# A change to a kernel

A Trainium2 kernel in raw Bass. Each change is traced through the code before it is run; then its result is given, and at the end why.

## The inputs

From the reference program:

~~~python
kernel_name = 'mk_macaron_d1_jaxref_r8_c2b3c5'
~~~

The reference program's inputs, by name, type and shape:

~~~text
L0_attn_x: float32 [16, 256, 128]
L0_attn_Wq: float32 [128, 128]
L0_attn_bq: float32 [128]
L0_attn_Wk: float32 [128, 128]
L0_attn_bk: float32 [128]
L0_attn_Wv: float32 [128, 128]
L0_attn_bv: float32 [128]
L0_attn_Wo: float32 [128, 128]
L0_attn_bo: float32 [128]
L0_ffn_w1_w: float32 [512, 128]
L0_ffn_w1_s: float32 [512]
L0_ffn_w2_w: float32 [512, 128]
L0_ffn_w2_s: float32 [512]
L0_ffn_h1_w: float32 [512, 512]
L0_ffn_h1_s: float32 [512]
L0_ffn_h2_w: float32 [512, 512]
L0_ffn_h2_s: float32 [512]
L0_ffn_w3_w: float32 [128, 512]
L0_ffn_w3_s: float32 [128]
~~~

## The kernel

This version passes the check below. Parts that the changes do not touch are left out, as marked.

~~~python
from contextlib import ExitStack
import concourse.bass as bass
from concourse import mybir
F32 = mybir.dt.float32
F32R = mybir.dt.float32r
I32 = mybir.dt.int32
ALU = mybir.AluOpType
ACT = mybir.ActivationFunctionType
AX = mybir.AxisListType
P = 128
BANKS = 8
TOK = 512
TT = TOK // P
HT = 4
SLOTS = 4
EPS = 1e-5
RSQRT_MAGIC = 0x5F3759DF
NEWTON = 3
HEADS, HD = 16, 8
PAIRS = HEADS // 2
SEQ = 256
SCALE = HD ** -0.5
# ... lines 23 to 29 stand in the diff
def macaron_kernel(nc, x, w_ffn, w_att, s12, sg, s3, bqk, bv, bo, eye, out):
    NT = x.shape[0] // P
    NB = NT // TT
    NP = NB // 2
    NBATCH = x.shape[0] // SEQ
# ... lines 35 to 41 stand in the diff
            return c.enter_context(nc.sbuf_tensor(name, shape, dt))
        def sem(name):
            return ctx.enter_context(nc.semaphore(name))
        bank = [ctx.enter_context(nc.psum_tensor(f"bank{i}", [P, 512], F32)) for i in range(BANKS)]
        X = sb("X", [P, NT, P])
        WH = sb("WH", [P, W_CHUNKS, 512], F32R)
        WL = sb("WL", [P, W_CHUNKS, 512], F32R)
        WA = sb("WA", [P, 4, P])
        S12 = sb("S12", [P, 2, HT])
        SG = sb("SG", [P, 2, HT])
# ... lines 52 to 55 left out
        BO = sb("BO", [1, P])
        EYE = sb("EYE", [P, P])
        ONES = sb("ONES", [P, 2 * SEQ])
# ... lines 59 to 64 left out
        half = sb("half", [P, 8], I32)
# ... lines 66 to 78 left out
        silu = sb("silu", [P, SLOTS, TOK], F32, ffn)
        full = sb("full", [P, SLOTS, TOK], F32, ffn)
# ... lines 81 to 83 left out
        yT = sb("yT", [P, 2, TOK], F32, ffn)
        ffn.close()
        att = ExitStack()
        QA, KA = [None] * 2, [None] * 2
# ... lines 88 to 94 stand in the diff
        o_sum = sb("o_sum", [P, 2, HEADS], F32, att)
        o_nat = sb("o_nat", [P, 2, P], F32, att)
        onT = sb("onT", [P, SEQ], F32, att)
        neg_max = sb("neg_max", [P, 2, HEADS], F32, att)
        m_parts = sb("m_parts", [HEADS, 2, SEQ], F32R, att)
        att.close()
        consts_in = sem("consts_in")
        x_in = sem("x_in")
        w_in = [sem(f"w_in{i}") for i in range(3)]
        ones_set = sem("ones_set")
        c15_set = sem("c15_set")
# ... lines 106 to 116 left out
        rstd_done = sem("rstd_done")
# ... lines 118 to 129 left out
        g_hi = sem("g_hi")
        g_lo = sem("g_lo")
        out_mm = sem("out_mm")
        y_scaled = sem("y_scaled")
# ... lines 134 to 142 stand in the diff
        k_mm = sem("k_mm")
        v_mm = sem("v_mm")
        q_hi = sem("q_hi")
        q_lo = sem("q_lo")
        k_hi = sem("k_hi")
        k_lo = sem("k_lo")
        v_set = sem("v_set")
        qk_written = sem("qk_written")
        qk_loaded = sem("qk_loaded")
        a_mm = sem("a_mm")
        max_done = sem("max_done")
        m_T = sem("m_T")
        m_hi = sem("m_hi")
        m_lo = sem("m_lo")
        m_loaded = sem("m_loaded")
        b_mm = sem("b_mm")
        exp_done = sem("exp_done")
        pv_mm = sem("pv_mm")
        o_out = sem("o_out")
# ... lines 162 to 167 left out
        att_added = sem("att_added")
        N_CONSTS = 11
        L2_LAST = HT * 2
        NORMS1 = NP + NPAIR - 1
        XN1 = NB + NPAIR
        L1_TILES = HT * 2
        HID_TILES = HT * 4
        block = ctx.enter_context(nc.Block())
# ... lines 176 to 181 stand in the diff
            eng.wait_ge(hid_mm, NP * HID_TILES - L2_LAST)
        @block.sync
        def _(sp):
            def weights(c):
                if c >= 3:
                    sp.wait_ge(w_lo, c - 2)
                sp.dma_start(raw[:, c % 3, :], w_ffn[:, c, :]).then_inc(w_in[c % 3], 16)
            def load_x(i):
                sp.dma_start(X[:, 8 * i:8 * i + 8, :], x_t[:, 8 * i:8 * i + 8, :]).then_inc(x_in, 16)
# ... lines 191 to 193 left out
            for dst, src in ((EYE[:, :], eye), (S12[:, :, :], s12), (SG[:, :, :], sg), (S3[:, :], s3),
                             (BQK[:, :], bqk), (BO[:, :], bo), (WA[:, :, :], w_att)):
                sp.dma_start(dst, src).then_inc(consts_in, 16)
            for t in range(TT):
                sp.dma_start(BV[:, t, :], bv.partition_broadcast(P)).then_inc(consts_in, 16)
            weights(2)
            for c in range(3, W_CHUNKS):
                weights(c)
# ... lines 202 to 229 stand in the diff
                    for c in range(2):
# ... lines 231 to 266 stand in the diff
            sp.wait_ge(stored, 16 * NP)
        @block.gpsimd
        def _(pool):
            pool.memset(C15[:, :], 1.5).then_inc(c15_set, 1)
            pool.memset(ONES[:, :], 1.0).then_inc(ones_set, 1)
            pool.wait_ge(c15_set, 1)
            def rsqrt_steps(n, base, width=8):
# ... lines 274 to 276 left out
                for it in range(NEWTON):
                    last = it == NEWTON - 1
                    for step in range(4):
                        if step == 0:
                            ins = pool.tensor_tensor(a, y, y, op=ALU.mult)
                        elif step == 1:
                            ins = pool.tensor_tensor(a, a, v, op=ALU.mult)
                        elif step == 2:
                            ins = pool.tensor_tensor(a, a, C15[:, 0:width], op=ALU.add)
                        else:
                            ins = pool.tensor_tensor(y, y, a, op=ALU.mult)
                        if last and step == 3:
                            ins.then_inc(rstd_done, 1)
                        else:
                            k += 1
                            ins.then_inc(newton_step, 1)
                            pool.wait_ge(newton_step, base + k)
            K = 4 * NEWTON - 1
            def norms(first, last, width):
# ... lines 296 to 308 stand in the diff
        def _(act):
# ... lines 310 to 316 stand in the diff
            def split_x(n, j):
                act.wait_ge(xT_done, n + 1)
                A.activation(x_hi[:, j, :], bank[6 + j][:, :], ACT.Copy).then_inc(xhi_done, 1)
            def layer1(n0, j, between={}):
                def hi(t):
                    act.wait_ge(h_full, n0 + t + 1)
                    A.activation(act_hi[0][:, j, t, :], silu[:, t, :], ACT.Copy).then_inc(h_hi, 1)
                for t in range(HT):
                    n = n0 + t
                    act.wait_ge(gate_mm, n + 1)
                    wait(act, h_lo, n - SLOTS + 1)
                    A.activation(silu[:, t, :], bank[t % 2][:, :], ACT.Silu,
                                 scale=S12[:, 0, t:t + 1]).then_inc(silu_done, 1)
# ... lines 330 to 334 left out
            def hidden(n0, layer, j):
                for t in range(HT):
                    n = n0 + t
                    act.wait_ge(hid_mm, n + 1)
                    act.wait_ge(g_lo, n + 1)
                    A.activation(full[:, t, :], bank[4 + t % 2][:, :], ACT.Gelu,
                                 scale=SG[:, layer, t:t + 1])
                    A.activation(act_hi[1 + layer][:, j, t, :], bank[4 + t % 2][:, :], ACT.Gelu,
                                 scale=SG[:, layer, t:t + 1]).then_inc(g_hi, 1)
            def output(n, j):
                act.wait_ge(out_mm, n + 1)
                A.activation(yT[:, j, :], bank[6 + j][:, :], ACT.Copy, scale=S3H[:, 0:1]).then_inc(y_scaled, 1)
            def x_to_sbuf(q):
                act.wait_ge(a_xT, q + 1)
# ... lines 349 to 355 stand in the diff
                A.activation(qk[:, 2, :], bank[6][:, :], ACT.Identity, bias=BQK[:, 1:2]).then_inc(k_hi, 1)
            def ffn_phase(f):
                t1, t2, nb = f * NB * HT, f * NP * HID_TILES, f * NB
                def body(i, more=True):
                    g = t2 + HID_TILES * i
# ... lines 361 to 363 left out
                    if into_att:
                        x_to_sbuf(0)
# ... lines 366 to 392 left out
                else:
                    layer1(t1, 0, {2: lambda: o_to_sbuf(NBATCH - 1)})
                    layer1(t1 + HT, 1)
                with act.Fori(0, NP - 1) as i:
                    body(i)
# ... lines 398 to 457 stand in the diff
            D = nc.vector
            D.sem_inc(g_lo, SLOTS)
            D.sem_inc(x_added, CREDIT)
            def weight_lo(c):
                dve.wait_ge(w_hi, c + 1)
                D.tensor_tensor(WL[:, c, :], raw[:, c % 3, :], WH[:, c, :].bitcast(F32), op=ALU.subtract)\
# ... lines 464 to 468 left out
            def norm_steps(n, tile0, width=8):
                def s_stats():
                    for t in range(width):
                        ins = D.bn_stats(stats[:, t, :], X[:, bass.ds(tile0 + t, 1), :])
                    ins.then_inc(stats_done, 1)
                def s_moments():
# ... lines 475 to 478 left out
                    ins.then_inc(moments_done, 1)
# ... lines 480 to 499 left out
            def low_x(n, j):
                dve.wait_ge(xhi_done, n + 1)
                D.tensor_tensor(x_lo[:, j, :], bank[6 + j][:, :], x_hi[:, j, :].bitcast(F32), op=ALU.subtract)\
                    .then_inc(xlo_done, 1)
# ... lines 504 to 533 left out
            def low_qk(q, c):
                hi, lo, b = ((q_hi, q_lo, 7), (k_hi, k_lo, 6))[c // 2]
                dve.wait_ge(hi, q + 1)
                D.scalar_tensor_tensor(out=qk[:, c + 1, :], in0=bank[b][:, :],
                                       scalar=BQK[:, c // 2:c // 2 + 1], in1=qk[:, c, :].bitcast(F32),
                                       op0=ALU.add, op1=ALU.subtract).then_inc(lo, 1)
            def set_v(q, par):
                dve.wait_ge(v_mm, q + 1)
                for t in range(TT):
                    ins = D.tensor_tensor(
                        V[par][:, t, 0:HEADS * VW].rearrange("p (h v) -> p h v", v=VW)[:, :, 0:HD],
                        bank[7][:, P * t:P * t + P].rearrange("p (h v) -> p h v", v=HD),
                        BV[:, t, :].rearrange("p (h v) -> p h v", v=HD), op=ALU.add)
                ins.then_inc(v_set, 1)
            def clear_v():
                for par in range(2):
                    D.memset(V[par][:, :, :], 0.0).then_inc(v_set, 1)
                dve.wait_ge(v_set, 2)
                for par in range(2):
                    ones_of = V[par][:, :, 0:HEADS * VW].rearrange("p t (h v) -> p t h v", v=VW)
# ... lines 554 to 566 stand in the diff
            def norm_o(b):
                for qt in range(2):
                    dve.wait_ge(o_tok, 2 * b + qt + 1)
                    D.reciprocal(o_sum[:, qt, :], o_of(qt)[:, :, HD]).then_inc(sums_inv, 1)
            def scale_o(b):
                for qt in range(2):
                    dve.wait_ge(sums_inv, 2 * b + qt + 1)
                    D.tensor_tensor(o_nat[:, qt, :].rearrange("p (h v) -> p h v", v=HD),
                                    o_of(qt)[:, :, 0:HD],
                                    o_sum[:, qt, :].unsqueeze(2).broadcast_to([P, HEADS, HD]),
                                    op=ALU.mult).then_inc(o_norm, 1)
            def add_att(b, tile0):
                dve.wait_ge(y_mm, b + 1)
                xs = X[:, bass.ds(tile0, 2), :]
                D.tensor_tensor(xs, bank[7][:, 0:SEQ].rearrange("p (t d) -> p t d", t=2), xs, op=ALU.add)\
                    .then_inc(att_added, 1)
            def ffn_phase(f):
# ... lines 584 to 619 left out
                if f == 0:
# ... lines 621 to 632 left out
                    D.tensor_scalar(S3H[:, :], S3[:, :], 0.5, None, ALU.mult).then_inc(s3_half, 1)
# ... lines 634 to 644 left out
                    D.tensor_copy(flag[:, :], bank[4][0:1, 0:1]).then_inc(flag_set, 1)
                else:
                    b = NBATCH - 1
                    layer1(t1, 0, {0: lambda: norm_o(b), 1: lambda: scale_o(b)})
                    layer1(t1 + HT, 1, {0: lambda: add_att(b, 2 * b)})
                with dve.Fori(0, NP - 1) as i:
# ... lines 651 to 692 stand in the diff
                    steps, norm = norm_steps(norm_of(q), 4 * q, 4), (norm_of(q), 4 * q, 4)
                elif not more:
# ... lines 695 to 702 stand in the diff
                att_body(2 * n, 0)
# ... lines 704 to 709 stand in the diff
            T = nc.tensor
            T.sem_inc(pv_mm, CREDIT)
            MM = T.matmul
            def split_mm(dst, w, xs, general):
# ... lines 714 to 716 left out
                for k, (a, b) in enumerate(todo):
                    ins = MM(dst, a, b, start=k == 0, stop=k == len(todo) - 1)
# ... lines 719 to 721 left out
            def layer1(n0, nblk, j, general, between={}):
                pe.wait_ge(xlo_done, nblk + 1)
                xs = [(x_hi[:, j, :], x_lo[:, j, :])]
                for t in range(HT):
                    n = n0 + t
                    wait(pe, silu_done, n - 1)
                    split_mm(bank[t % 2][:, :], [w_of(C_W1, t)], xs, general).then_inc(gate_mm, 1)
                    wait(pe, h_full, n - 1)
# ... lines 730 to 746 left out
            def transpose_x(nx, j):
# ... lines 748 to 750 left out
                ins.then_inc(xT_done, 1)
            def transpose_y(nblk, j):
                pe.wait_ge(y_scaled, nblk + 1)
                for t in range(TT):
                    ins = T.transpose(bank[6 + j][:, P * t:P * t + P], yT[:, j, P * t:P * t + P], EYE[:, :])
                ins.then_inc(y_back, 1)
            def transpose_att(q, t0):
                pe.wait_ge(xn_done, NB + q + 1)
                for t in range(TT):
                    ins = T.transpose(bank[6][:, P * t:P * t + P], xn[:, t0 + t, :], EYE[:, :])
                ins.then_inc(a_xT, 1)
            def project_q(q):
                pe.wait_ge(a_xT_sb, q + 1)
                MM(bank[7][:, :], WA[:, 0, :], xT[:, :], start=True, stop=True).then_inc(q_mm, 1)
            def project_k(q):
                pe.wait_ge(a_xT_sb, q + 1)
                MM(bank[6][:, :], WA[:, 1, :], xT[:, :], start=True, stop=True).then_inc(k_mm, 1)
            def project_v(q):
                for t in range(TT):
                    ins = MM(bank[7][:, P * t:P * t + P], xT[:, P * t:P * t + P], WA[:, 2, :],
# ... lines 771 to 810 stand in the diff
                                          EYE[:, :])
                    ins.then_inc(o_tok, 1)
            def transpose_o(b):
                pe.wait_ge(o_norm, 2 * b + 2)
                for qt in range(2):
                    ins = T.transpose(bank[6][:, P * qt:P * qt + P], o_nat[:, qt, :], EYE[:, :])
                ins.then_inc(on_T, 1)
            def project_out(b):
                pe.wait_ge(on_T_sb, b + 1)
                for qt in range(2):
                    dst = bank[7][:, P * qt:P * qt + P]
                    MM(dst, onT[:, P * qt:P * qt + P], WA[:, 3, :], start=True, stop=False)
                    ins = MM(dst, ONES[0:1, 0:P], BO[0:1, :], start=False, stop=True)
                ins.then_inc(y_mm, 1)
            def ffn_bodies(f, general):
                t1, t2, nb, nx = f * NB * HT, f * NP * HID_TILES, f * NB, f * XN1
                def body(i, more=True):
# ... lines 828 to 851 left out
                    else:
                        if into_att:
                            pe.wait_ge(q_lo, 1)
                            project_v(0)
                            pe.wait_ge(k_lo, 1)
                        else:
                            pe.wait_ge(x_added, nb + 2 * i + CREDIT)
                        output(nb + 2 * i, 0, g + 3 * HT, general)
                        if into_att:
                            pe.wait_ge(v_set, 4 + 1)
                        output(nb + 2 * i + 1, 1, g + 4 * HT, general)
                    transpose_y(nb + 2 * i, 0)
# ... lines 864 to 870 stand in the diff
                    layer1(t1, nb, 0, general,
                           {1: tokens, 2: lambda: transpose_o(b), 3: lambda: project_out(b)})
                    layer1(t1 + HT, nb + 1, 1, general)
                    pe.wait_ge(att_added, NBATCH)
                with pe.Fori(0, NP - 1) as i:
                    body(i)
                body(NP - 1, more=False)
            def ffn_phase(f, low_weights):
                if f == 0:
# ... lines 880 to 887 left out
                    MM(bank[4][0:1, 0:1], ONES[:, 0:1], lo_max[:, W_CHUNKS:W_CHUNKS + 1],
# ... lines 889 to 891 left out
                with pe.If_ne(low_weights, 0):
                    ffn_bodies(f, True)
                with pe.Else():
# ... lines 895 to 964 stand in the diff
                att_body(2 * n, 0)
# ... lines 966 to 971 stand in the diff
    import concourse.bacc as bacc
    from concourse.bass_utils import run_bass_kernel_spmd
    g = {k.removeprefix("L0_"): np.asarray(v) for k, v in inputs.items()}
    x = g["attn_x"]
    def columns(v):
# ... lines 977 to 991 stand in the diff
    }
    arrays = {k: np.ascontiguousarray(v) for k, v in arrays.items()}
    nc = bacc.Bacc("TRN2", target_bir_lowering=False, num_devices=1)
    args = {k: nc.dram_tensor(k, v.shape, F32, kind="ExternalInput").ap() for k, v in arrays.items()}
    out = nc.dram_tensor("out", arrays["x"].shape, F32, kind="ExternalOutput").ap()
    macaron_kernel(nc, out=out, **args)
    r = run_bass_kernel_spmd(nc, [arrays], core_ids=[0])
    return r.results[0]["out"].reshape(x.shape)
~~~

## The check

Each version is built for the chip and then run in the instruction-level simulator with its race detector on. The run must end, and the outputs must be finite and agree with the reference within bounds. A version can fail by a data race, a semaphore race, a deadlock, NaN or inf, wrong values, a read of memory that it has not written, or a refusal by the build. The simulator fills memory that was never written with NaN and refuses most reads of bytes that still belong to an earlier tile. The race detector takes semaphore waits and drains, with what follows from them, as order. Queue order serves between TensorE's matmuls and transposes, except in the row-tile case below; on another engine it does not order a compute instruction's write after an earlier compute instruction's read, whatever the distance. It also counts as data races, when nothing orders them, two engines on one PSUM bank and 32-partition quadrant, reads included; two matmuls from different row tiles of one tiling mode into one bank and quadrant; and two Pool instructions in which different Q7 cores both read or both write the same 16 partitions, the cores being counted from each operand's start partition. A wait on an engine's compute instruction covers its earlier compute instructions. Most reads of SBUF or PSUM bytes last written under another tensor's name are refused, padding included.

## Change 1, to the kernel above

~~~diff
--- before.py
+++ after.py
@@ -23,7 +23,9 @@
 VW = HD + 1
 VROW = 168
 UNITS = 16
-SKEW = 4
+GROUPS = 4
+SKEW = 7
+A_BANKS = (0, 1, 5) * 4 + (0, 1, 5, 1)
 CREDIT = 2
 W_CHUNKS = 11
 C_W1, C_W2, C_H1, C_H2, C_W3 = 0, 1, 2, 6, 10
@@ -35,7 +37,7 @@
     NPAIR = NBATCH // 2
     x_t = x.rearrange("(t p) d -> p t d", p=P)
     out_t = out.rearrange("(t p) d -> p t d", p=P)
-    qk_scratch = nc.dram_tensor("qk_scratch", (2, P, 4, 2 * SEQ), F32).ap()
+    qk_scratch = nc.dram_tensor("qk_scratch", (2, 2, 2, 2, HD, PAIRS, 2 * SEQ), F32).ap()
     ctx = ExitStack()
     with ctx:
         def sb(name, shape, dt=F32, c=ctx):
@@ -88,7 +90,7 @@
         qk = sb("qk", [P, 4, 2 * SEQ], F32R, att)
         V = [sb(f"V{i}", [P, TT, VROW], F32, att) for i in range(2)]
         for i in range(2):
-            KA[i] = sb(f"KA{i}", [P, HEADS, 2 * SEQ], F32R, att)
+            KA[i] = sb(f"KA{i}", [P, PAIRS, 2 * SEQ], F32R, att)
             QA[i] = sb(f"QA{i}", [P, PAIRS, 2 * SEQ], F32R, att)
         probs = sb("probs", [P, 8, 2 * SEQ], F32, att)
         oT = sb("oT", [P, 4, SEQ], F32, att)
@@ -134,9 +136,7 @@
         y_back = sem("y_back")
         x_added = sem("x_added")
         stored = sem("stored")
-        k_zero = sem("k_zero")
         pads_in = sem("pads_in")
-        qa_cleared = sem("qa_cleared")
         a_xT = sem("a_xT")
         a_xT_sb = sem("a_xT_sb")
         q_mm = sem("q_mm")
@@ -176,6 +176,15 @@
         def wait(eng, s, v):
             if not isinstance(v, int) or v > 0:
                 eng.wait_ge(s, v)
+        def a_unit(u):
+            return u // 8, u // 2 % GROUPS, u % 2
+        def b_unit(v):
+            return v // 4, v // 2 % 2, v % 2
+        def in_step(u, prev, own=True):
+            at = [(0, u - SKEW)] if own else []
+            if prev:
+                at.append((1, u - SKEW + UNITS))
+            return [(d, v) for d, v in at if 0 <= v < UNITS + 3]
         def norm_of(q):
             return NP + q - 1
         def l2_over(eng):
@@ -202,28 +211,29 @@
                 if c % 3 == 0:
                     load_x(c // 3)
             def pad(par):
-                sp.wait_ge(k_zero, par + 1)
                 for s in range(2):
                     row = 64 * s + 32
-                    sp.dma_start(KA[par][row:row + 2, s:HEADS:2, :].bitcast(F32),
-                                 ONES[0:2, :].unsqueeze(1).broadcast_to([2, PAIRS, 2 * SEQ])).then_inc(pads_in, 16)
-                    sp.dma_start(QA[par][row:row + 32, :, :].bitcast(F32),
-                                 KA[par][64:96, 0:HEADS:2, :].bitcast(F32)).then_inc(pads_in, 16)
+                    sp.dma_start(KA[par][row:row + 2, :, :].bitcast(F32),
+                                 ONES[0:2, :].unsqueeze(1).broadcast_to([2, PAIRS, 2 * SEQ]))\
+                      .then_inc(pads_in, 16)
             def write_qk(q, par):
-                for c, lo in ((0, q_lo), (2, k_lo)):
+                for w, lo in ((0, q_lo), (1, k_lo)):
                     sp.wait_ge(lo, q + 1)
-                    sp.dma_start(qk_scratch[par][:, c:c + 2, :], qk[:, c:c + 2, :].bitcast(F32))\
-                      .then_inc(qk_written, 16)
+                    for s in range(2):
+                        sp.dma_start(qk_scratch[par, w, s].rearrange("c d hp t -> (d hp) c t"),
+                                     qk[64 * s:64 * s + 64, 2 * w:2 * w + 2, :].bitcast(F32))\
+                          .then_inc(qk_written, 16)
             def load_qk(q, par):
-                sp.wait_ge(qk_written, 32 * q + 32)
-                src = qk_scratch[par].rearrange("(hp s d) c t -> s c d hp t", s=2, d=HD)
+                sp.wait_ge(qk_written, 64 * q + 64)
                 for s in range(2):
-                    for r in range(4):
-                        row = 64 * s + HD * r
-                        sp.dma_start(QA[par][row:row + HD, :, :].bitcast(F32), src[s, r % 2])\
-                          .then_inc(qk_loaded, 16)
-                        sp.dma_start(KA[par][row:row + HD, s:HEADS:2, :].bitcast(F32), src[s, 2 + r // 2])\
-                          .then_inc(qk_loaded, 16)
+                    sp.dma_start(QA[par][64 * s:64 * s + 32, :, :].bitcast(F32).rearrange("r hp t -> r (hp t)"),
+                                 qk_scratch[par, 0, s].rearrange("c d hp t -> (c d) (hp t)").unsqueeze(0)
+                                 .broadcast_to([2, 2 * HD, PAIRS * 2 * SEQ])).then_inc(qk_loaded, 16)
+                    for c in range(2):
+                        row = 64 * s + 16 * c
+                        sp.dma_start(KA[par][row:row + 16, :, :].bitcast(F32).rearrange("r hp t -> r (hp t)"),
+                                     qk_scratch[par, 1, s, c].rearrange("d hp t -> d (hp t)").unsqueeze(0)
+                                     .broadcast_to([2, HD, PAIRS * 2 * SEQ])).then_inc(qk_loaded, 16)
             def place_max(b, par, bb):
                 sp.wait_ge(m_lo, b + 1)
                 for s in range(2):
@@ -231,36 +241,29 @@
                         row = 64 * s + 32 + c
                         sp.dma_start(QA[par][row:row + 1, :, SEQ * bb:SEQ * bb + SEQ].bitcast(F32),
                                      m_parts[s:HEADS:2, c, :].bitcast(F32)).then_inc(m_loaded, 16)
+            l2_over(sp)
+            pad(0)
             write_qk(0, 0)
+            load_qk(0, 0)
             sp.wait_ge(g_lo, NP * HID_TILES + SLOTS)
-            pad(0)
-            load_qk(0, 0)
+            pad(1)
             write_qk(1, 1)
-            sp.wait_ge(out_mm, NB)
-            pad(1)
             load_qk(1, 1)
-            place_max(0, 0, 0)
-            def att_body(i, par, ahead=True, more=True):
+            def att_body(i, par, first=False, ahead=True, load=True):
+                place_max(2 * i, par, 0)
+                if not first and load:
+                    sp.wait_ge(b_mm, 2 * UNITS * i)
+                    load_qk(i + 1, 1 - par)
                 place_max(2 * i + 1, par, 1)
                 if ahead:
                     write_qk(i + 2, par)
-                if more:
-                    place_max(2 * i + 2, 1 - par, 0)
-                if ahead:
-                    sp.wait_ge(b_mm, 2 * UNITS * (i + 1))
-                    for s in range(2):
-                        row = 64 * s + 32
-                        sp.dma_start(QA[par][row:row + 2, :, :].bitcast(F32),
-                                     KA[par][row + 2:row + 4, s:HEADS:2, :].bitcast(F32))\
-                          .then_inc(qa_cleared, 16)
-                    load_qk(i + 2, par)
-            att_body(0, 0)
+            att_body(0, 0, first=True)
             att_body(1, 1)
             with sp.Fori(1, NPAIR // 2 - 1) as n:
                 att_body(2 * n, 0)
                 att_body(2 * n + 1, 1)
             att_body(NPAIR - 2, 0, ahead=False)
-            att_body(NPAIR - 1, 1, ahead=False, more=False)
+            att_body(NPAIR - 1, 1, ahead=False, load=False)
             with sp.Fori(0, NP) as i:
                 sp.wait_ge(x_added, NB + 2 * i + 2 + CREDIT)
                 sp.dma_start(out_t[:, bass.ds(8 * i, 8), :], X[:, bass.ds(8 * i, 8), :]).then_inc(stored, 16)
@@ -296,13 +299,6 @@
                 with pool.Fori(first, last) as n:
                     rsqrt_steps(n, K * n, width)
             norms(0, NP + 1, 8)
-            pool.wait_ge(rstd_done, NP + 1)
-            l2_over(pool)
-            pool.memset(KA[0][:, :, :].bitcast(F32), 0.0).then_inc(k_zero, 1)
-            pool.wait_ge(k_zero, 1)
-            pool.wait_ge(g_lo, NP * HID_TILES + SLOTS)
-            pool.memset(KA[1][:, :, :].bitcast(F32), 0.0).then_inc(k_zero, 1)
-            pool.wait_ge(k_zero, 2)
             norms(NP + 1, NORMS1, 4)
             norms(NORMS1, NORMS1 + NP, 8)
         @block.scalar
@@ -310,7 +306,6 @@
             A = nc.scalar
             A.sem_inc(g_hi, CREDIT)
             A.sem_inc(exp_done, CREDIT)
-            A.sem_inc(o_out, CREDIT)
             def weight_hi(c):
                 act.wait_ge(w_in[c % 3], 16 * (c // 3 + 1))
                 A.activation(WH[:, c, :], raw[:, c % 3, :], ACT.Copy).then_inc(w_hi, 1)
@@ -349,7 +344,7 @@
                 A.activation(xT[:, :], bank[6][:, :], ACT.Copy).then_inc(a_xT_sb, 1)
             def high_q(q):
                 act.wait_ge(q_mm, q + 1)
-                wait(act, qk_written, 32 * q)
+                wait(act, qk_written, 64 * q)
                 A.activation(qk[:, 0, :], bank[7][:, :], ACT.Identity, bias=BQK[:, 0:1]).then_inc(q_hi, 1)
             def high_k(q):
                 act.wait_ge(k_mm, q + 1)
@@ -398,60 +393,58 @@
                 body(NP - 1, more=False)
             act.wait_ge(consts_in, 16 * N_CONSTS)
             ffn_phase(0)
-            def exp_unit(b, u):
-                n = UNITS * b + u
-                act.wait_ge(b_mm, n + 1)
-                act.wait_ge(pv_mm, 4 * b + u // 4 - 2 + 1 + CREDIT)
-                A.activation(probs[:, u % 8, :], bank[2 + u % 2][:, :], ACT.Exp, scale=SCALE)\
+            def exp_unit(b, v):
+                act.wait_ge(b_mm, UNITS * b + v + 1)
+                act.wait_ge(pv_mm, GROUPS * b + v // 4 - 2 + 1 + CREDIT)
+                A.activation(probs[:, v % 8, :], bank[2 + v % 2][:, :], ACT.Exp, scale=SCALE)\
                     .then_inc(exp_done, 1)
-            def evacuate_o(b, g):
-                act.wait_ge(pv_mm, 4 * b + g + 1 + CREDIT)
-                A.activation(oT[:, g, :], bank[4 + g % 2][:, 0:SEQ], ACT.Copy).then_inc(o_out, 1)
+            def evacuate_o(b, half):
+                act.wait_ge(pv_mm, GROUPS * b + 2 * half + 2 + CREDIT)
+                A.activation(oT[:, 2 * half:2 * half + 2, :], bank[4][:, :], ACT.Copy).then_inc(o_out, 1)
             def split_max(b):
                 act.wait_ge(m_T, b + 1)
                 wait(act, m_loaded, 64 * b)
-                A.activation(m_parts[:, 0, :], bank[7][0:HEADS, 0:SEQ], ACT.Copy).then_inc(m_hi, 1)
+                A.activation(m_parts[:, 0, :], bank[6][0:HEADS, 0:SEQ], ACT.Copy).then_inc(m_hi, 1)
             def o_to_sbuf(b):
                 act.wait_ge(on_T, b + 1)
                 A.activation(onT[:, :], bank[6][:, 0:SEQ], ACT.Copy).then_inc(on_T_sb, 1)
-            def attend(b, more=True, before=True, ahead=None, last=False):
-                for u in range(UNITS + SKEW):
-                    if u == 2 and before:
-                        evacuate_o(b - 1, 3)
-                    if u == 7 and before:
+            def attend(b, prev=True, own=True, steps=UNITS, ahead=None):
+                for u in range(steps):
+                    for d, v in in_step(u, prev, own):
+                        if v < UNITS:
+                            exp_unit(b - d, v)
+                        if v == 11:
+                            evacuate_o(b - d, 0)
+                        if v == UNITS + 2:
+                            evacuate_o(b - d, 1)
+                    if u == 1 and own:
+                        split_max(b)
+                    if u == 4 and ahead is not None:
+                        x_to_sbuf(ahead)
+                    if u == 6 and ahead is not None:
+                        high_q(ahead)
+                    if u == 7 and ahead is not None:
+                        high_k(ahead)
+                    if u == SKEW + 7 and own and prev:
                         o_to_sbuf(b - 1)
-                    if u >= SKEW:
-                        v = u - SKEW
-                        exp_unit(b, v)
-                        if v >= 7 and (v - 7) % 4 == 0:
-                            evacuate_o(b, (v - 7) // 4)
-                    if ahead is not None and u == 11:
-                        x_to_sbuf(ahead)
-                    if ahead is not None and u == 13:
-                        high_q(ahead)
-                    if ahead is not None and u == 14:
-                        high_k(ahead)
-                    if last and u == 14:
-                        act.wait_ge(qk_written, 32 * NPAIR)
+                    if u == 3 and not own:
+                        act.wait_ge(qk_written, 64 * NPAIR)
                         split_x(NB, 0)
                         split_x(NB + 1, 1)
-                    if u == 18 and more:
-                        split_max(b + 1)
             x_to_sbuf(1)
             high_q(1)
             high_k(1)
-            split_max(0)
-            def att_body(i, ahead=True, more=True, first=False):
-                attend(2 * i, before=not first)
-                attend(2 * i + 1, more=more, ahead=i + 2 if ahead else None, last=not more)
+            def att_body(i, ahead=True, first=False):
+                attend(2 * i, prev=not first)
+                attend(2 * i + 1, ahead=i + 2 if ahead else None)
             att_body(0, first=True)
             att_body(1)
             with act.Fori(1, NPAIR // 2 - 1) as n:
                 att_body(2 * n)
                 att_body(2 * n + 1)
             att_body(NPAIR - 2, ahead=False)
-            att_body(NPAIR - 1, ahead=False, more=False)
-            evacuate_o(NBATCH - 1, 3)
+            att_body(NPAIR - 1, ahead=False)
+            attend(NBATCH, own=False, steps=SKEW + 3)
             ffn_phase(1)
         @block.vector
         def _(dve):
@@ -554,13 +547,13 @@
                     D.memset(ones_of[:, :, :, HD:VW], 1.0).then_inc(v_set, 1)
             def max_unit(b, u):
                 dve.wait_ge(a_mm, UNITS * b + u + 1)
-                qt, hp = u // PAIRS, u % PAIRS
-                D.tensor_reduce(neg_max[:, qt, 2 * hp:2 * hp + 2],
-                                bank[u % 2][:, :].rearrange("p (h k) -> p h k", h=2), axis=AX.X,
+                qt, j, s = a_unit(u)
+                D.tensor_reduce(neg_max[:, qt, 4 * j + s:4 * j + 4:2],
+                                bank[A_BANKS[u]][:, :].rearrange("p (h k) -> p h k", h=2), axis=AX.X,
                                 op=ALU.max, negate=True).then_inc(max_done, 1)
             def low_max(b):
                 dve.wait_ge(m_hi, b + 1)
-                D.tensor_tensor(m_parts[:, 1, :], bank[7][0:HEADS, 0:SEQ], m_parts[:, 0, :].bitcast(F32),
+                D.tensor_tensor(m_parts[:, 1, :], bank[6][0:HEADS, 0:SEQ], m_parts[:, 0, :].bitcast(F32),
                                 op=ALU.subtract).then_inc(m_lo, 1)
             def o_of(qt):
                 return bank[6 + qt][:, :].rearrange("p (h v) -> p h v", v=32)
@@ -651,42 +644,38 @@
                     body(i)
                 body(NP - 1, more=False)
             ffn_phase(0)
-            def attend(b, more=True, before=True, steps=(), norm=None, ahead=None, v_pair=None):
-                for u in range(UNITS + SKEW):
-                    if more and u < UNITS:
+            def attend(b, prev=True, prev2=True, more=True, steps=(), norm=None, ahead=None, v_pair=None):
+                for u in range(UNITS):
+                    if more:
                         max_unit(b + 1, u)
-                    if u == 2 and norm is not None:
+                    if u == 1 and prev2:
+                        add_att(b - 2, 2 * b - 4)
+                    if u == 2:
+                        low_max(b)
+                    if u == 3 and norm is not None:
                         n, tile0, width = norm
                         normalise(n, tile0, 0)
                         if width > 4:
                             normalise(n, tile0 + 4, 4)
-                    if u == 4 and before:
+                    if u == 6 and v_pair is not None:
+                        set_v(*v_pair)
+                    if u == 7 and ahead is not None:
+                        low_qk(ahead, 0)
+                    if u == 8 and ahead is not None:
+                        low_qk(ahead, 2)
+                    if u >= 7:
+                        for step in steps[u - 7:u - 6]:
+                            step()
+                    if u == SKEW + 5 and prev:
                         norm_o(b - 1)
-                    if u == 5 and before:
+                    if u == SKEW + 6 and prev:
                         scale_o(b - 1)
-                    if u == 11 and before:
-                        add_att(b - 1, 2 * b - 2)
-                    if u >= 9:
-                        for step in steps[u - 9:u - 8]:
-                            step()
-                    if u == 14 and ahead is not None:
-                        low_qk(ahead, 0)
-                    if u == 15 and ahead is not None:
-                        low_qk(ahead, 2)
-                    if u == 14 and v_pair is not None:
-                        set_v(*v_pair)
-                    if u == 18 and more:
-                        low_max(b + 1)
-                if not more:
-                    low_x(NB, 0)
-                    low_x(NB + 1, 1)
             for u in range(UNITS):
                 max_unit(0, u)
                 if u == 5:
                     low_qk(1, 0)
                 if u == 6:
                     low_qk(1, 2)
-            low_max(0)
             def att_body(i, par, ahead=True, more=True, first=False):
                 if ahead:
                     q = i + 2
@@ -695,8 +684,9 @@
                     steps, norm = norm_steps(NORMS1, 0), (NORMS1, 0, 8)
                 else:
                     steps, norm = (), None
-                attend(2 * i, before=not first, steps=steps, v_pair=(i + 1, 1 - par) if more else None)
-                attend(2 * i + 1, more=more, norm=norm, ahead=i + 2 if ahead else None)
+                attend(2 * i, prev=not first, prev2=not first, steps=steps,
+                       v_pair=(i + 1, 1 - par) if more else None)
+                attend(2 * i + 1, prev2=not first, more=more, norm=norm, ahead=i + 2 if ahead else None)
             att_body(0, 0, first=True)
             att_body(1, 1)
             with dve.Fori(1, NPAIR // 2 - 1) as n:
@@ -704,6 +694,9 @@
                 att_body(2 * n + 1, 1)
             att_body(NPAIR - 2, 0, ahead=False)
             att_body(NPAIR - 1, 1, ahead=False, more=False)
+            add_att(NBATCH - 2, 2 * NBATCH - 4)
+            low_x(NB, 0)
+            low_x(NB + 1, 1)
             ffn_phase(1)
         @block.tensor
         def _(pe):
@@ -771,40 +764,43 @@
                              start=True, stop=True)
                 ins.then_inc(v_mm, 1)
             def max_scores(b, par, bb, u):
-                qt, hp = u // PAIRS, u % PAIRS
-                wait(pe, max_done, UNITS * b + u - 1)
-                for s in range(2):
-                    ins = MM(bank[u % 2][:, SEQ * s:SEQ * s + SEQ],
-                             QA[par][:, hp, SEQ * bb + P * qt:SEQ * bb + P * qt + P],
-                             KA[par][:, 2 * hp + s, SEQ * bb:SEQ * bb + SEQ], start=True, stop=True)
+                qt, j, s = a_unit(u)
+                ahead = next(d for d in range(1, UNITS) if A_BANKS[u - d] == A_BANKS[u])
+                wait(pe, max_done, UNITS * b + u - ahead + 1)
+                rows = slice(64 * s, 64 * s + 32)
+                for i in range(2):
+                    ins = MM(bank[A_BANKS[u]][:, SEQ * i:SEQ * i + SEQ],
+                             QA[par][rows, 2 * j + i, SEQ * bb + P * qt:SEQ * bb + P * qt + P],
+                             KA[par][rows, 2 * j + i, SEQ * bb:SEQ * bb + SEQ], start=True, stop=True)
                 ins.then_inc(a_mm, 1)
-            def scores(b, par, bb, u):
-                hp, kt = u // 2, u % 2
-                pe.wait_ge(exp_done, UNITS * b + u - 1 + CREDIT)
-                for s in range(2):
-                    ins = MM(bank[2 + u % 2][:, SEQ * s:SEQ * s + SEQ],
-                             KA[par][:, 2 * hp + s, SEQ * bb + P * kt:SEQ * bb + P * kt + P],
-                             QA[par][:, hp, SEQ * bb:SEQ * bb + SEQ], start=True, stop=True)
+            def scores(b, par, bb, v):
+                j, kt, s = b_unit(v)
+                pe.wait_ge(exp_done, UNITS * b + v - 1 + CREDIT)
+                rows = slice(64 * s, 64 * s + 34)
+                for i in range(2):
+                    ins = MM(bank[2 + v % 2][:, SEQ * i:SEQ * i + SEQ],
+                             KA[par][rows, 2 * j + i, SEQ * bb + P * kt:SEQ * bb + P * kt + P],
+                             QA[par][rows, 2 * j + i, SEQ * bb:SEQ * bb + SEQ], start=True, stop=True)
                 ins.then_inc(b_mm, 1)
-            def weigh(b, par, bb, g):
-                pe.wait_ge(exp_done, UNITS * b + 4 * g + 4 + CREDIT)
-                pe.wait_ge(o_out, 4 * b + g - 1 + CREDIT)
-                for kt in range(2):
-                    for h in range(4):
-                        col = VW * (4 * g + h)
-                        slot = (4 * g + 2 * (h // 2) + kt) % 8
-                        ins = MM(bank[4 + g % 2][32 * h:32 * h + 32, 0:SEQ],
-                                 V[par][:, 2 * bb + kt, col:col + 32],
-                                 probs[:, slot, SEQ * (h % 2):SEQ * (h % 2) + SEQ],
-                                 start=kt == 0, stop=kt == 1, tile_position=(0, 32 * h))
-                ins.then_inc(pv_mm, 1)
+            def weigh(b, par, bb, g, kt):
+                pe.wait_ge(exp_done, UNITS * b + 4 * g + 2 * kt + 2 + CREDIT)
+                if kt == 0 and g % 2 == 0:
+                    wait(pe, o_out, 2 * b + g // 2)
+                for h in range(4):
+                    col = VW * (4 * g + h)
+                    ins = MM(bank[4][32 * h:32 * h + 32, SEQ * (g % 2):SEQ * (g % 2) + SEQ],
+                             V[par][:, 2 * bb + kt, col:col + 32],
+                             probs[:, (4 * g + 2 * kt + h % 2) % 8, SEQ * (h // 2):SEQ * (h // 2) + SEQ],
+                             start=kt == 0, stop=kt == 1, tile_position=(0, 32 * h))
+                if kt == 1:
+                    ins.then_inc(pv_mm, 1)
             def max_rows(b):
                 pe.wait_ge(max_done, UNITS * b + UNITS)
                 for qt in range(2):
-                    ins = T.transpose(bank[7][0:HEADS, P * qt:P * qt + P], neg_max[:, qt, :], EYE[:, :])
+                    ins = T.transpose(bank[6][0:HEADS, P * qt:P * qt + P], neg_max[:, qt, :], EYE[:, :])
                 ins.then_inc(m_T, 1)
             def tokens_of_o(b):
-                pe.wait_ge(o_out, 4 * b + 4 + CREDIT)
+                pe.wait_ge(o_out, 2 * b + 2)
                 for qt in range(2):
                     for g in range(4):
                         ins = T.transpose(bank[6 + qt][:, P * g:P * g + P], oT[:, g, P * qt:P * qt + P],
@@ -864,7 +860,6 @@
                     transpose_y(nb + 2 * i + 1, 1)
                 if f == 1:
                     b = NBATCH - 1
-                    weigh(b, 1, 1, 3)
                     def tokens():
                         pe.wait_ge(xlo_done, NB + 2)
                         tokens_of_o(b)
@@ -895,70 +890,71 @@
                     ffn_bodies(f, False)
             low_weights = T.alloc_register("low_weights")
             ffn_phase(0, low_weights)
-            def attend(b, pair, par, bb, more=True, before=True, ahead=None, v_pair=None):
+            def attend(b, pair, par, bb, prev=True, prev2=True, own=True, more=True, steps=UNITS,
+                       ahead=None, v_pair=None):
                 npar, nbb = (par, 1) if bb == 0 else (1 - par, 0)
+                ppar, pbb = (par, 0) if bb == 1 else (1 - par, 1)
                 if more and nbb == 0:
-                    pe.wait_ge(pads_in, 64 * (npar + 1))
-                    pe.wait_ge(qk_loaded, 256 * (pair + 2))
-                    if not (isinstance(pair, int) and pair == 0):
-                        pe.wait_ge(qa_cleared, 32 * pair)
-                for u in range(UNITS + SKEW):
-                    if more and u < UNITS:
+                    pe.wait_ge(pads_in, 32 * (npar + 1))
+                    pe.wait_ge(qk_loaded, 96 * (pair + 2))
+                for u in range(steps):
+                    if more:
                         max_scores(b + 1, npar, nbb, u)
-                    if u == 1 and before:
-                        weigh(b - 1, *((1 - par, 1) if bb == 0 else (par, 0)), 3)
-                    if u == 3 and before:
-                        pe.wait_ge(m_lo, b + 1)
-                        tokens_of_o(b - 1)
-                    if u == 6 and before:
-                        transpose_o(b - 1)
-                    if u == 9 and before:
-                        project_out(b - 1)
-                    if u == 10 and ahead is not None:
-                        transpose_att(ahead, 0)
-                    if u == 12 and ahead is not None:
-                        pe.wait_ge(att_added, b)
-                        project_q(ahead)
-                    if u == 13 and ahead is not None:
-                        project_k(ahead)
-                    if u == 13 and v_pair is not None:
-                        if before:
-                            pe.wait_ge(att_added, b)
-                        project_v(v_pair)
-                    if u == 12 and not more:
-                        pe.wait_ge(att_added, b)
+                    for d, v in in_step(u, prev, own):
+                        at = (b - d, par, bb) if d == 0 else (b - d, ppar, pbb)
+                        if d == 0 and v == 0:
+                            pe.wait_ge(m_loaded, 64 * (b + 1))
+                        if v < UNITS:
+                            scores(*at, v)
+                        if v >= 4 and v % 4 == 0:
+                            weigh(*at, v // 4 - 1, 0)
+                        if v >= 6 and v % 4 == 2:
+                            weigh(*at, v // 4 - 1, 1)
+                    if u == 0 and prev2:
+                        project_out(b - 2)
+                    if u == 1 and own:
+                        if not prev2:
+                            pe.wait_ge(m_lo, b) if prev else pe.wait_ge(k_lo, 2)
+                        max_rows(b)
+                    if u == 2 and not own:
+                        pe.wait_ge(att_added, b - 1)
                         transpose_x(XN1, 0)
                         transpose_x(XN1 + 1, 1)
-                    if u == SKEW:
-                        pe.wait_ge(m_loaded, 64 * (b + 1))
-                    if u >= SKEW:
-                        v = u - SKEW
-                        scores(b, par, bb, v)
-                        if v >= 5 and (v - 5) % 4 == 0:
-                            weigh(b, par, bb, (v - 5) // 4)
-                    if u == UNITS + 1 and more:
-                        if v_pair is not None:
+                    if u == 4 and ahead is not None:
+                        pe.wait_ge(m_lo, b + 1)
+                        transpose_att(ahead, 0)
+                    if u == 5 and v_pair is not None:
+                        pe.wait_ge(att_added, b - 1) if prev2 else pe.wait_ge(q_lo, 2)
+                        project_v(v_pair)
+                    if u == 6 and ahead is not None:
+                        pe.wait_ge(att_added, b - 1) if prev2 else pe.wait_ge(v_set, 4 + 2)
+                        project_q(ahead)
+                    if u == 7 and ahead is not None:
+                        project_k(ahead)
+                    if u == SKEW + 4 and own and prev:
+                        if ahead is not None:
+                            pe.wait_ge(k_lo, ahead + 1)
+                        elif v_pair is not None:
                             pe.wait_ge(v_set, 4 + v_pair + 1)
-                        elif ahead is not None:
-                            pe.wait_ge(q_lo, ahead + 1)
                         else:
-                            pe.wait_ge(att_added, b)
-                        max_rows(b + 1)
+                            pe.wait_ge(att_added, b - 1)
+                            pe.wait_ge(m_lo, b + 1)
+                        tokens_of_o(b - 1)
+                    if u == SKEW + 7 and own and prev:
+                        transpose_o(b - 1)
             pe.wait_ge(x_added, NB + CREDIT)
             transpose_att(1, 4)
-            pe.wait_ge(pads_in, 64)
-            pe.wait_ge(qk_loaded, 256)
+            pe.wait_ge(pads_in, 32)
+            pe.wait_ge(qk_loaded, 96)
             for u in range(UNITS):
                 max_scores(0, 0, 0, u)
                 if u == 2:
                     project_q(1)
                 if u == 3:
                     project_k(1)
-            pe.wait_ge(q_lo, 2)
-            max_rows(0)
             def att_body(i, par, ahead=True, more=True, first=False):
-                attend(2 * i, i, par, 0, before=not first, v_pair=i + 1 if more else None)
-                attend(2 * i + 1, i, par, 1, more=more, ahead=i + 2 if ahead else None)
+                attend(2 * i, i, par, 0, prev=not first, prev2=not first, v_pair=i + 1 if more else None)
+                attend(2 * i + 1, i, par, 1, prev2=not first, more=more, ahead=i + 2 if ahead else None)
             att_body(0, 0, first=True)
             att_body(1, 1)
             with pe.Fori(1, NPAIR // 2 - 1) as n:
@@ -966,6 +962,7 @@
                 att_body(2 * n + 1, 1)
             att_body(NPAIR - 2, 0, ahead=False)
             att_body(NPAIR - 1, 1, ahead=False, more=False)
+            attend(NBATCH, NPAIR, 0, 0, own=False, more=False, steps=SKEW + 3)
             ffn_phase(1, low_weights)
 def kernel(**inputs):
     import numpy as np
@@ -977,15 +974,18 @@
         return v.reshape(-1, P).T
     def k_major(w):
         return w.T.reshape(-1, P, w.shape[0]).transpose(1, 0, 2)
+    def by_pair(v):
+        return np.moveaxis(v.reshape(*v.shape[:-1], PAIRS, 2, HD), -3, -1).reshape(v.shape)
     ffn = [k_major(g[n]).reshape(P, -1, 512) for n in ("ffn_w1_w", "ffn_w2_w", "ffn_h1_w", "ffn_h2_w", "ffn_w3_w")]
     arrays = {
         "x": x.reshape(-1, P),
         "w_ffn": np.concatenate(ffn, axis=1),
-        "w_att": np.stack([g["attn_" + n].T for n in ("Wq", "Wk", "Wv", "Wo")], axis=1),
+        "w_att": np.stack([by_pair(g["attn_" + n].T) for n in ("Wq", "Wk")]
+                          + [g["attn_" + n].T for n in ("Wv", "Wo")], axis=1),
         "s12": np.stack([columns(g["ffn_w1_s"]), columns(g["ffn_w2_s"])], axis=1),
         "sg": np.stack([columns(g["ffn_h1_s"]), columns(g["ffn_h2_s"])], axis=1),
         "s3": columns(g["ffn_w3_s"]),
-        "bqk": np.stack([g["attn_bq"], g["attn_bk"]], axis=1),
+        "bqk": np.stack([by_pair(g["attn_bq"]), by_pair(g["attn_bk"])], axis=1),
         "bv": g["attn_bv"],
         "bo": g["attn_bo"].reshape(1, P),
         "eye": np.eye(P, dtype=np.float32),
~~~

### Trace

1. Hunks in order.
- Constants: `SKEW = 7`, `GROUPS`, 16-entry `A_BANKS` over banks 0, 1, 5.
- `qk_scratch` reshaped; `KA` shrinks from 16 to 8 columns of 512.
- `k_zero` and `qa_cleared` removed.
- `a_unit`, `b_unit`, `in_step` added.
- SP: pads, scratch writes, loads and `place_max` rescheduled; counts now 64, 96 and 32.
- Pool: `KA` clears removed.
- ACT: `exp_unit`, `evacuate_o` by halves from bank 4, `split_max` from bank 6, new `attend`.
- DVE: `max_unit` index and bank, `low_max` from bank 6, new `attend`.
- PE: `max_scores`, `scores`, `weigh`, `max_rows`, `attend` rewritten.
- Host: `by_pair` permutes q/k columns and biases.

2. Layout. `by_pair` turns (pair, 2, d) into (2, d, pair), so qk row = 64s + 8d + hp. `write_qk` reads rows 64s..64s+63 and writes `"(d hp) c t"`: d stride 8*512, hp stride 512, mergeable. `load_qk` puts q rows as hi, lo, hi, lo (8 each) and k rows as hi, hi, lo, lo. Products are hi·hi, lo·hi, hi·lo and lo·lo, all four once. Source and destination DMA shapes differ ([2,16,4096] against [32,4096]) with equal counts; the kept `place_max` line also pairs [1,8,256] with [8,256]. Values agree.

3. Are unwritten rows read after the clears go? `max_scores` takes rows 64s..64s+31, all loaded. `scores` takes 64s..64s+33; the last two of `KA` are ones by `pad`, those of `QA` come from `place_max`, with `m_loaded >= 64*(b+1)`. Rows 34..63 are never touched. Counts: pads 2 DMAs = 32 per parity, loads 2 + 4 = 6 DMAs = 96, writes 4 DMAs = 64. All match the waits.

4. Do row tiles collide? `scores` uses bank 2+v%2 with s = v%2, so bank 2 always has rows 0 and bank 3 rows 64. In `max_scores` bank 0 sees u=0 (s=0) and u=3 (s=1): ahead=3, so u=3 waits for `max_done` 16b+1, the reduce of unit 0. u=1 wraps to index 15 (bank 1), ahead=2, waits 16b. u=0 has ahead=4, waits 16b-3, unit 12 reduced. u=2 waits 16b-1, unit 14. u=15 waits 16b+14, unit 13. Each reuse follows its reduce.

5. Head map. `a_unit` pair 2j+i, side s is head 4j+2i+s; `neg_max[:, qt, 4*j+s:4*j+4:2]` gives 4j+s and 4j+s+2. For `weigh`, h = 2i+s sits in slot 4g+2kt+h%2, half h//2, the unit `exp_unit` wrote. These agree.

6. Bank 4 and `probs`. Groups run g0 kt0, g0 kt1, g1 kt0, g1 kt1. A start in g1 clears bits of g0 only after g0 is complete, and the data stays, by the PSUM page of the Trainium skill. g=2 kt0 waits for `o_out` 2b+1; g=0 waits for 2b. `evacuate_o(b,0)` at v=11 waits for `pv_mm` of g=1, issued at v=10, so no cycle. The step u=9 case: own v=2, previous v=18; PE issues the last weigh, ACT evacuates, and own v=4 at u=11 reuses bank 4. `exp_unit` v=0 waits for 4b-1 groups, which frees slots 0 to 3. `evacuate_o` passes [P,2,256] out against [P,512] in, equal counts; the printed lines do not settle whether the builder wants equal shapes.

7. Banks 6 and 7 in `attend(b)`. `project_out(b-2)` at u=0 waits for `on_T_sb`, which frees bank 6 for `max_rows(b)`. `transpose_att` waits for `m_lo` b+1. `project_q` and `project_v` wait for `att_added` b-1. `tokens_of_o` waits for `k_lo` or `v_set`, both after `low_max` on DVE, or else for `att_added` b-1 and `m_lo` b+1. `transpose_o` waits for both `o_norm`. These close.

8. What about `neg_max`, whose reader moved? The declaration is `neg_max = sb("neg_max", [P, 2, HEADS], ...)`, where 2 is qt, so there is one copy for all batches. Formerly `max_rows(b+1)` stood at u=UNITS+1 of `attend(b)`, after which the next batch's units came. Now `max_rows(b)` is at u=1 of `attend(b)`, after units of b+1 begin.

Trace b=0 on PE:
- prologue: `max_scores(0,0..15)`, `a_mm` reaches 16.
- `attend(0)` u=0: `max_scores(1,0)`, waits `max_done` 13, `a_mm` becomes 17.
- u=1: `max_scores(1,1)`, waits `max_done` 16, `a_mm` becomes 18.
- then `pe.wait_ge(k_lo, 2)` and `max_rows(0)`, waiting for `max_done` 16, reading all of `neg_max`.

DVE: after `max_unit(0,15)`, `attend(0)` u=0 runs `max_unit(1,0)` under `dve.wait_ge(a_mm, 17)` only. It writes `neg_max[:, 0, 0:4:2]`. Nothing between makes it wait for `m_T` of batch 0; the first link on DVE behind `max_rows(0)` is the `a_mm` 19 wait of `max_unit(1,2)` at u=2, after `max_unit(1,0)` and `(1,1)`.

9. Could another wait order the pair? For read before write, `a_mm` 17 or 18 would have to come from a PE instruction after `max_rows(0)`, but both precede it. For write before read, PE would need `max_done` 17 or more before `max_rows`; its waits are 13, 16 and 16. `k_lo` 2 comes from `low_qk(1, 2)` in the DVE prologue at u=6, earlier still. Unit 2's score issue follows `max_rows`, so only units 0 and 1 are exposed.

10. Middle trip, b=6: `max_unit(7,0)` waits for `a_mm` 113, given at PE u=0; `max_rows(6)` waits for `max_done` 112. `project_out(4)` in between waits for `on_T_sb`, older. The race repeats. At b = NBATCH-1, `more=False` drops the writes, so only that trip is clean.

11. Numerically, columns 0 to 3 of qt 0 may carry the next batch's maxima; softmax cancels a shared shift, so values may well remain near the reference. The overlap of bytes and the lack of order remain regardless of values.

12. Weighing. The DVE write of `neg_max` for b+1 against the PE read for b is unordered on every schedule, first at `attend(0)`. The shape difference in `evacuate_o` is only a possible build refusal, and no other place opened. The forecast is a data race reported on `neg_max`.

Verdict before the run: it fails with a data race (chance of passing: 4 in 100).

### Result

The version failed with a semaphore race.

~~~text
SemaphoreRace: PE (I-5341) waits for semaphore $138 pads_in >= 32, which can be met by SP (I-87) (incremented it to 16), SP (I-88) (incremented it to 32) and also by SP (I-103) (incremented it to 48), SP (I-104) (incremented it to 64): on hardware the wait may pass after either.
~~~

## Trying a fix

PE's wait `pads_in >= 32` should count `pad(0)`'s two DMAs, I-87 and I-88 (16, 32). The change put `pad(1)` (I-103, I-104: 48, 64) before `write_qk(1, 1)`, whose `q_lo` wait formerly placed it after `max_unit(0, 5)`, hence after PE's wait. No wait now orders these increments after that wait or `pad(0)`'s increments. The repair can supply such order; waiting for 32 inside `pad(1)` does so directly and keeps the new schedule. Steps 8 to 10 hold a second fault: `max_unit(b + 1, 0)` waits only for `a_mm` 16b+17, given before `max_rows(b)` reads the same `neg_max`. Issuing `max_rows(b)` before the first `max_scores` of b+1, with `project_out(b - 2)` kept ahead to free bank 6, orders that read.

~~~diff
--- before.py
+++ after.py
@@ -212,4 +212,5 @@
                     load_x(c // 3)
             def pad(par):
+                wait(sp, pads_in, 32 * par)
                 for s in range(2):
                     row = 64 * s + 32
@@ -899,4 +900,10 @@
                     pe.wait_ge(qk_loaded, 96 * (pair + 2))
                 for u in range(steps):
+                    if u == 0 and prev2:
+                        project_out(b - 2)
+                    if u == 0 and own:
+                        if not prev2:
+                            pe.wait_ge(m_lo, b) if prev else pe.wait_ge(k_lo, 2)
+                        max_rows(b)
                     if more:
                         max_scores(b + 1, npar, nbb, u)
@@ -911,10 +918,4 @@
                         if v >= 6 and v % 4 == 2:
                             weigh(*at, v // 4 - 1, 1)
-                    if u == 0 and prev2:
-                        project_out(b - 2)
-                    if u == 1 and own:
-                        if not prev2:
-                            pe.wait_ge(m_lo, b) if prev else pe.wait_ge(k_lo, 2)
-                        max_rows(b)
                     if u == 2 and not own:
                         pe.wait_ge(att_added, b - 1)
~~~

The wait for 32 makes 48 and 64 follow both counted increments, for every PE wait on parity 0. `max_rows(b)` now precedes the `a_mm` count that releases `max_unit(b + 1, 0)`. Its `max_done` wait needs only units issued in the previous `attend`, so no deadlock is expected, and no space or count changes. The remaining risk is a further fault that the first message hid, most likely in SBUF ranges shared with left-out FFN lines. Chance of passing: 77 in 100.

The patched version failed with a data race.

~~~text
RaceCondition: Single-core race (core 0)
WRITE(V0) without proper synchronization with prior op READ(V0) which is PE instruction #1086, but this WRITE is only synchronized with PE instructions through #1079.
Prior Instruction I-5740 :  PE Matmult wait:S[exp_done]>=32 out=[dt.float32@bank4_set+256:[[512, 32], [1, 256]]] in=[dt.float32@probs_set+2048:[[4096, 128], [1, 256]], dt.float32@V0_set+444:[[672, 128], [1, 32]]] start_tensor_calc=True stop_tensor_calc=False tile_size=(128, 32) tile_position=(0, 0) 
Current Instruction I-2726 : DVE TensorTensor out=[dt.float32@V0_set+336:[[672, 128], [9, 16], [1, 8]]] in=[dt.float32@bank7_set+256:[[512, 128], [1, 128]], dt.float32@BV_set+256:[[512, 128], [1, 128]]] op=AluOpType.add 
~~~

### A second try, on top of the first

The first message is gone and the run got further; a fault it hid now shows. The read has `exp_done` 32 = 16 + 4*3 + 2 + CREDIT and V0 column 444 = 2*168 + 9*12: it is `weigh(1, par 0, bb 1, 3, 0)`. With `SKEW = 7` and the carried tail, that is v = 16 at u = 7 of `attend(2)`. The write is likely `set_v(2, 0)`, at DVE's u = 6, released by `project_v(2)` at PE's u = 5: `v_mm` cannot cover the later weighing. Batch b-1 finishes at v = 18, u = 9, with `pv_mm` at `GROUPS * b + CREDIT`. The write must wait for that. At u = 9 PE needs only reduces DVE has issued, and `v_set` still comes before PE's u = 11 wait can block a score that DVE needs.

~~~diff
--- before.py
+++ after.py
@@ -659,5 +659,6 @@
                         if width > 4:
                             normalise(n, tile0 + 4, 4)
-                    if u == 6 and v_pair is not None:
+                    if u == 9 and v_pair is not None:
+                        dve.wait_ge(pv_mm, GROUPS * b + CREDIT)
                         set_v(*v_pair)
                     if u == 7 and ahead is not None:
~~~

The `pv_mm` count arrives with the last weighing of batch b-1, so all its reads of `V` precede the write; at b = 0 the credit alone meets it. PE at u = 9 waits for unit 6, already reduced, and bank 7 stays untouched until `tokens_of_o` at u = 11 has waited for `v_set`. No cycle follows. What could still fail is an SBUF overlap at the FFN borders or another hidden reuse across the longer tail. Chance of passing: 77 in 100.

The patched version passed the check.

The check confirms that no fault is reported with all hunks in place; the patched version was not run on a chip. Both reported faults are cured. The `max_rows` hunk answers a race that no message named and no run tested alone. It gives up an overlap: PE now waits for all 16 reduces of batch b before the first `max_scores` of b+1, where a second copy of `neg_max` would keep them apart.

## Why change 1 failed

The Trainium skill's DMA page gives the rule: DMAs in flight that share a semaphore can fill each other's count. Where DMAs in flight can so fill a count, an increment that the wait did not count needs order after the wait or after the counted increments. Before the change, the `q_lo` link supplied the first kind of order. The wait is meant to guarantee the ones in `KA[0]` rows 32, 33, 96 and 97, which `scores` reads. No run showed stale data there.

The second fault has its own rule: a wait on a PE instruction covers only PE's earlier ones, so `v_mm` protects `V` only from weighings issued before `project_v`. The old schedule had that: `weigh(b - 1, ..., 3)` stood at u = 1 and `project_v` at u = 13.

The trace in hindsight. Step 3 went wrong: "Counts: pads 2 DMAs = 32 per parity ... All match the waits." It checked totals and assumed that only `pad(0)` could make up the first 32.

The `neg_max` race of steps 8 to 10 follows from the printed code, though neither message names it.

Step 7 closed `project_v` on bank 7 alone and never asked who still reads `V`. The first try missed this too. In an even `attend` from i = 1, the weighing of batch b-1 runs on to u = 9, and the run after the first try reported the race. Step 12's "no other place opened" was therefore false.

To carry over. When a change reorders DMAs that increment a shared semaphore, or drops a wait between them, check for each wait that the later DMAs cannot be issued until that wait has passed or the earlier increments have been awaited. A matching total does not show this. When a change makes a pipeline's tail longer, check again each write to a buffer that the tail still reads.
